# A change to a kernel

A Trainium2 kernel in Tile for eight cores. Each change is traced through the code before it is run; then its result is given, and at the end why.

## The inputs

From the reference program:

~~~python
kernel_name = 'mk_conv_seq_d2_conv_nchw512_367a32'
~~~

The reference program's inputs, by name, type and shape, before any split over the cores:

~~~text
x: bfloat16 [8, 512, 32, 32]
L0_conv_gn1_scale: bfloat16 [512]
L0_conv_gn1_bias: bfloat16 [512]
L0_conv_w_qkv: bfloat16 [1536, 512]
L0_conv_b_qkv: bfloat16 [1536]
L0_conv_w_proj: bfloat16 [512, 512]
L0_conv_b_proj: bfloat16 [512]
L0_conv_gn2_scale: bfloat16 [512]
L0_conv_gn2_bias: bfloat16 [512]
L1_conv_v_qkv: bfloat16 [1536, 512]
L1_conv_g_qkv: bfloat16 [1536]
L1_conv_v_out: bfloat16 [512, 512]
L1_conv_g_out: bfloat16 [512]
~~~

## The kernel

This version passes the check below.

~~~python
import ml_dtypes
import numpy as np
from concourse import mybir
from concourse.libnrt import (
    PhysicalAddress,
    get_dma_mask_from_physical,
    logical_to_physical_core_id,
)
import concourse.bass as bass
BF = mybir.dt.bfloat16
F32 = mybir.dt.float32
ACTF = mybir.ActivationFunctionType
ALU = mybir.AluOpType
AX = mybir.AxisListType
ENG = mybir.EngineType
GROUPS8 = [list(range(8))]
RT2 = 2.0 ** -0.5
ALL = ("core_a", "core_b", "hbm")
QB = 2
def input_shard_spec():
    return {
        "x": (ALL, None, None, None),
        "L0_conv_w_proj": (ALL, None),
        "L1_conv_v_out": (ALL, None),
        "L1_conv_g_out": (ALL,),
    }
def kernel(tc, ins, outs):
    nc = tc.nc
    te, ve, se, ge, sy = nc.tensor, nc.vector, nc.scalar, nc.gpsimd, nc.sync
    out = outs[0]
    se.preload_act_table_set("natural_log_exp_and_others")
    ident_d = nc.inline_tensor(np.eye(128, dtype=ml_dtypes.bfloat16), "ident_c")
    bd = np.kron(np.eye(8), np.full((16, 16), 1.0 / 16.0)).astype(np.float32)
    bd_d = nc.inline_tensor(bd, "bdiag_c")
    from contextlib import ExitStack
    st = ExitStack()
    cp = st.enter_context(tc.sbuf_pool(name="persist", bufs=1))
    ps = st.enter_context(tc.psum_pool(name="psum", bufs=1))
    def ps_s(shape=(128, 2, 512), dt=F32, name="pss"):
        return ps.tile(list(shape), dt, name=name, tag="S", bufs=3)
    def ps_mm(shape=(128, 512), dt=F32, name="psmm"):
        return ps.tile(list(shape), dt, name=name, tag="mm", bufs=2)
    xb = cp.tile([128, 4, 1024], BF, name="xb")
    xv = ins["x"][:, :, :, :].rearrange("b (m p) h w -> p (b m) (h w)", p=128)
    wn = cp.tile([128, 4, 3, 512], BF, name="wn", tag="P", bufs=4)
    wv = ins["L0_conv_w_qkv"][:, :].rearrange(
        "(p two s j) c -> two p j s c", two=2, s=3, j=64
    )
    prow = cp.tile([20, 128], BF, name="prow")
    prow2 = cp.tile([25, 128], BF, name="prow2")
    ge.memset(prow2[:], 0.0)
    def rows(eng, t, name, off, n):
        eng.dma_start(out=t[off : off + n, :], in_=ins[name][:].rearrange("(m p) -> m p", p=128))
    def load_wn(eng, p):
        for two in range(2):
            eng.dma_start(out=wn[two * 64 : two * 64 + 64, p], in_=wv[two, p])
    ident = cp.tile([128, 128], BF, name="ident")
    sy.dma_start(out=xb[:, 0], in_=xv[:, 0])
    se.dma_start(out=ident[:], in_=ident_d[:, :])
    sy.dma_start(out=xb[:, 1], in_=xv[:, 1])
    rows(se, prow, "L0_conv_gn1_scale", 0, 4)
    sy.dma_start(out=xb[:, 2], in_=xv[:, 2])
    rows(se, prow, "L0_conv_gn1_bias", 4, 4)
    sy.dma_start(out=xb[:, 3], in_=xv[:, 3])
    bqv = ins["L0_conv_b_qkv"][:].rearrange("(p two s j) -> two p s j", two=2, s=3, j=64)
    for two in range(2):
        se.dma_start(out=prow[8:20, two * 64 : two * 64 + 64], in_=bqv[two])
    bdiag = cp.tile([128, 128], F32, name="bdiag")
    ge.dma_start(out=bdiag[:], in_=bd_d[:, :])
    load_wn(sy, 0)
    rows(ge, prow2, "L0_conv_b_proj", 0, 4)
    rows(ge, prow2, "L0_conv_gn2_scale", 4, 4)
    rows(ge, prow2, "L0_conv_gn2_bias", 8, 4)
    rows(ge, prow2, "L1_conv_g_qkv", 12, 12)
    ge.dma_start(out=prow2[24:25, 0:64], in_=ins["L1_conv_g_out"][:].rearrange("(a p) -> a p", a=1))
    for p in range(1, 4):
        load_wn(sy, p)
    vq = cp.tile([128, 12, 512], BF, name="vq", tag="vq")
    vqd = ins["L1_conv_v_qkv"][:, :].rearrange("(t p) c -> p t c", p=128)
    for q in range(3):
        sy.dma_start(out=vq[:, 4 * q : 4 * q + 4], in_=vqd[:, 4 * q : 4 * q + 4])
    vo = cp.tile([64, 512], BF, name="vo")
    sy.dma_start(out=vo[:], in_=ins["L1_conv_v_out"][:, :])
    wp = cp.tile([64, 512], BF, name="wp")
    sy.dma_start(out=wp[:], in_=ins["L0_conv_w_proj"][:, :])
    vsl = cp.tile([128, 12, 64], BF, name="vsl")
    pid = sy.partition_id()
    with nc.allow_non_contiguous_dma("column share"):
        sy.dma_start(out=vsl[:], in_=vqd[:, :, bass.ds(pid * 64, 64)])
    eps = cp.tile([128, 1], F32, name="eps")
    ge.memset(eps[:], 1e-5)
    tiny = cp.tile([128, 1], F32, name="tiny")
    ge.memset(tiny[:], 1e-30)
    ones = cp.tile([128, 128], BF, name="ones")
    ge.memset(ones[:], 1.0)
    man = st.enter_context(tc.manual_schedule(engines={ENG.PE}))
    wT = cp.tile([128, 2, 4, 4, 128], BF, name="wT", tag="wT")
    wvT = cp.tile([128, 4, 512], BF, name="wvT", tag="wvT")
    def tr_q(p, s, eng=None):
        pt = ps_mm((128, 4, 128), BF, "ptw")
        for k in range(4):
            te.transpose(pt[:, k], wn[:, p, s, k * 128 : k * 128 + 128], ident[:])
        dst = wT[:, s, p] if s < 2 else wvT[:, :, p * 128 : p * 128 + 128]
        if eng == "act":
            se.copy(dst, pt[:])
        else:
            ve.tensor_copy(dst, pt[:])
    wz = cp.tile([128, 512], BF, name="wz", tag="own")
    ve.memset(wz[:], 0.0)
    def warm(n):
        pw = ps_mm(name="pwarm")
        for _ in range(n):
            te.matmul(pw[:], wz[:, 0:128], wz[:], start=True, stop=True)
    warm(12)
    tr_q(0, 1, "act")
    tr_q(0, 0, "act")
    prm = cp.tile([128, 20], F32, name="prm")
    ptp = ps_mm((128, 20), BF, "ptprm")
    te.transpose(ptp[:], prow[:], ident[0:20, 0:20])
    ve.tensor_copy(prm[:], ptp[:])
    prm2 = cp.tile([128, 25], F32, name="prm2")
    def tr_prm2():
        ptp = ps_mm((128, 25), BF, "ptprm")
        te.transpose(ptp[:], prow2[:], ident[0:25, 0:25])
        ve.tensor_copy(prm2[:], ptp[:])
    def bq(p, s):
        return prm[:, 8 + 3 * p + s : 9 + 3 * p + s]
    def gn_affine(sts, gamma, beta, tag, shift=None):
        n = len(sts)
        pg = ps_mm((128, 4, 2), F32, "pg")
        for i, s_ in enumerate(sts):
            te.matmul(
                pg[:].rearrange("p m s -> p (m s)"),
                bdiag[:],
                s_[:].rearrange("p m s -> p (m s)"),
                start=(i == 0),
                stop=(i == n - 1),
            )
        gm = cp.tile([128, 4, 2], F32, name="gm" + tag)
        ve.tensor_scalar(gm[:], pg[:], 1.0 / n, None, op0=ALU.mult)
        var = cp.tile([128, 4], F32, name="var" + tag)
        ve.tensor_mul(var[:], gm[:, :, 0], gm[:, :, 0])
        ve.tensor_sub(var[:], gm[:, :, 1], var[:])
        rs = cp.tile([128, 4], F32, name="rs" + tag)
        se.activation(rs[:], var[:], ACTF.Ln, bias=eps[:])
        se.activation(rs[:], rs[:], ACTF.Exp, scale=-0.5)
        if shift is not None:
            ve.tensor_sub(gm[:, :, 0], gm[:, :, 0], shift)
        a = cp.tile([128, 4], F32, name="ga" + tag)
        ve.tensor_mul(a[:], rs[:], gamma)
        b = cp.tile([128, 4], F32, name="gb" + tag)
        ve.tensor_mul(b[:], gm[:, :, 0], a[:])
        ve.tensor_sub(b[:], beta, b[:])
        return a, b
    def bn_finish(bst_m, st2_m, shift=None):
        mv = cp.tile([128, 2], F32, name="mv", tag="mv", bufs=4)
        ve.bn_aggr(mv[:], bst_m)
        if shift is None:
            ve.tensor_copy(st2_m[:, 0:1], mv[:, 0:1])
        else:
            ve.tensor_add(st2_m[:, 0:1], mv[:, 0:1], shift)
        ve.scalar_tensor_tensor(
            st2_m[:, 1:2], st2_m[:, 0:1], st2_m[:, 0:1], mv[:, 1:2], op0=ALU.mult, op1=ALU.add
        )
    st2 = cp.tile([128, 4, 2], F32, name="st2a")
    bst = cp.tile([128, 4, 2, 6], F32, name="bsta")
    junk = cp.tile([128, 1024], BF, name="junk", tag="aT")
    se.activation(junk[:], xb[:, 1], ACTF.Copy, scale=1.0 / 1024, accum_out=st2[:, 1, 0:1])
    se.activation(junk[:], xb[:, 1], ACTF.Square, scale=1.0 / 32, accum_out=st2[:, 1, 1:2])
    for m in (0, 2, 3):
        for h in range(2):
            ve.bn_stats(bst[:, m, h], xb[:, m, h * 512 : h * 512 + 512])
        bn_finish(bst[:, m].rearrange("p a b -> p (a b)"), st2[:, m])
    warm(4)
    a1, b1 = gn_affine([st2], prm[:, 0:4], prm[:, 4:8], "1")
    warm(2)
    hn = cp.tile([128, 4, 1024], BF, name="hn", tag="hn")
    for h in range(2):
        for m in (3, 0, 1, 2):
            hs = slice(h * 512, h * 512 + 512)
            if m == 3:
                se.activation(hn[:, m, hs], xb[:, m, hs], ACTF.Identity, bias=b1[:, m : m + 1], scale=a1[:, m : m + 1])
            else:
                ve.tensor_scalar(
                    hn[:, m, hs], xb[:, m, hs], a1[:, m : m + 1], b1[:, m : m + 1], op0=ALU.mult, op1=ALU.add
                )
    qk = cp.tile([128, 2, 4, 1024], BF, name="qk", tag="qk")
    V = cp.tile([128, 8, 8, 65], BF, name="V")
    ge.memset(V[:, :, :, 64:65], 1.0)
    aT = cp.tile([128, 8, 512], BF, name="aT", tag="aT")
    ac = cp.tile([128, 4, 1024], BF, name="ac", tag="ac")
    zall = cp.tile([128, 2, 8, 4], F32, name="zall")
    def proj_qk(s, p, h):
        pm = ps_mm()
        for k in (0, 1, 2, 3):
            te.matmul(
                pm[:], wT[:, s, p, k], hn[:, k, h * 512 : h * 512 + 512],
                start=(k == 0), stop=(k == 3),
            )
        ve.tensor_scalar(
            qk[:, s, p, h * 512 : h * 512 + 512], pm[:], bq(p, s), None, op0=ALU.add
        )
    def proj_v(stile):
        pm = ps_mm()
        for k in range(4):
            te.matmul(
                pm[:], hn[:, k, stile * 128 : stile * 128 + 128], wvT[:, k],
                start=(k == 0), stop=(k == 3),
            )
        ve.tensor_copy(V[:, stile, :, 0:64], pm[:].rearrange("p (h j) -> p h j", j=64))
    Pt = {}
    def unit(half, p, s8):
        if s8 == 0:
            Pt[half, p] = cp.tile([128, 8, 2, 512], BF, name="P", tag="P", bufs=4)
        P = Pt[half, p]
        hs = slice(half * 512, half * 512 + 512)
        S = ps_s()
        for hd in range(2):
            pr = slice(hd * 64, hd * 64 + 64)
            te.matmul(
                S[:, hd], qk[pr, 1, p, s8 * 128 : s8 * 128 + 128], qk[pr, 0, p, hs],
                start=True, stop=True,
            )
        se.activation(P[:, s8], S[:], ACTF.Exp, scale=0.125)
    def attn_v(half, p, hd):
        P = Pt[half, p]
        h = 2 * p + hd
        av = ps_mm((128, 4, 65), name="av")
        for tt in range(4):
            for s8 in range(8):
                te.matmul(
                    av[:, tt], P[:, s8, hd, tt * 128 : tt * 128 + 128], V[:, s8, h],
                    start=(s8 == 0), stop=(s8 == 7),
                )
        ve.tensor_copy(zall[:, half, h], av[:, :, 64])
        rz = cp.tile([128, 4], F32, name="rz", tag="rz", bufs=4)
        ve.reciprocal(rz[:], zall[:, half, h])
        ve.tensor_mul(
            aT[:, half * 4 : half * 4 + 4, h * 64 : h * 64 + 64],
            av[:, :, 0:64],
            rz[:].unsqueeze(2).broadcast_to([128, 4, 64]),
        )
    def a_tr(half, p):
        pt = ps_mm((128, 4, 128), BF, "pta")
        for i in range(4):
            te.transpose(pt[:, i], aT[:, half * 4 + i, p * 128 : p * 128 + 128], ident[:])
        ve.tensor_scalar(
            ac[:, p, half * 512 : half * 512 + 512], pt[:].rearrange("p a b -> p (a b)"),
            bq(p, 2), None, op0=ALU.add,
        )
    every = cp.tile([128, 4, 4, 512], BF, name="every")
    def wcol(kind, k, m):
        return every[:, kind, k, m * 128 : m * 128 + 128]
    o1 = cp.tile([128, 4, 512], BF, name="o1")
    bst2 = cp.tile([128, 4, 2, 6], F32, name="bstb")
    st2h = [cp.tile([128, 4, 2], F32, name=f"st2b{h}") for h in range(2)]
    def proj_mm(pm, half, m, ks):
        for k in ks:
            te.matmul(
                pm, wcol(3, k, m), ac[:, k, half * 512 : half * 512 + 512],
                start=(k == 0), stop=(k == 3),
            )
    def proj_h0(m):
        pm = ps_mm()
        proj_mm(pm[:], 0, m, range(4))
        ve.bn_stats(bst2[:, m, 0], pm[:])
        ve.tensor_copy(o1[:, m], pm[:])
        bn_finish(bst2[:, m, 0], st2h[0][:, m], prm2[:, m : m + 1])
    own = cp.tile([128, 4, 4, 64], BF, name="own", tag="own")
    rw = cp.tile([128, 13], F32, name="rw")
    rw2 = cp.tile([128, 12], F32, name="rw2")
    rqk = cp.tile([128, 4], F32, name="rqk")
    vsg = cp.tile([128, 12, 64], BF, name="vsg")
    bstw = cp.tile([128, 13, 6], F32, name="bstw")
    mvw = cp.tile([128, 13, 2], F32, name="mvw")
    ge.memset(mvw[:], 1.0)
    def fold_st(t):
        if t < 12:
            ve.bn_stats(bstw[:, t], vq[:, t])
            ve.bn_aggr(mvw[:, t], bstw[:, t])
        else:
            ve.bn_stats(bstw[0:64, 12], vo[:])
            ve.bn_aggr(mvw[0:64, 12], bstw[0:64, 12])
    def fold_prep():
        ss = cp.tile([128, 13], F32, name="ssw")
        ve.tensor_mul(ss[:], mvw[:, :, 0], mvw[:, :, 0])
        ve.tensor_add(ss[:], ss[:], mvw[:, :, 1])
        se.activation(rw[:], ss[:], ACTF.Ln, scale=512.0)
        se.activation(rw[:], rw[:], ACTF.Exp, scale=-0.5)
        ve.tensor_mul(rw[:], rw[:], prm2[:, 12:25])
        ve.tensor_scalar(vo[:], vo[:], rw[0:64, 12:13], None, op0=ALU.mult)
        ve.tensor_mul(rw2[:], rw[:, 0:12], rw[:, 0:12])
        ve.tensor_mul(rqk[:], rw[:, 0:4], rw[:, 4:8])
        ve.tensor_mul(vsg[:], vsl[:], rw2[:].unsqueeze(2).broadcast_to([128, 12, 64]))
        ve.tensor_mul(vsl[:, 0:4], vsl[:, 0:4], rqk[:].unsqueeze(2).broadcast_to([128, 4, 64]))
    woT = cp.tile([128, 4, 64], BF, name="woT")
    def fold_tr():
        pt = ps_mm((128, 2, 4, 64), BF, "ptf")
        for k in range(4):
            te.transpose(pt[:, 0, k], vo[:, k * 128 : k * 128 + 128], ident[0:64, 0:64])
            te.transpose(pt[:, 1, k], wp[:, k * 128 : k * 128 + 128], ident[0:64, 0:64])
        ve.tensor_mul(woT[:], pt[:, 0], rw[:, 8:12].unsqueeze(2).broadcast_to([128, 4, 64]))
        ve.tensor_copy(own[:, 3], pt[:, 1])
    def fold_ab():
        pm = ps_mm((128, 2, 4, 64), name="pab")
        for k in range(4):
            ks = slice(k * 128, k * 128 + 128)
            for o in range(4):
                te.matmul(pm[:, 0, k], vq[:, 4 + o, ks], vsl[:, o], start=(o == 0), stop=(o == 3))
        for k in range(4):
            ks = slice(k * 128, k * 128 + 128)
            for o in range(4):
                te.matmul(pm[:, 1, k], vq[:, 8 + o, ks], woT[:, o], start=(o == 0), stop=(o == 3))
        ve.tensor_copy(own[:, 0:2], pm[:])
    def fold_g():
        pm = ps_mm((128, 4, 64), name="pgg")
        for k in range(4):
            ks = slice(k * 128, k * 128 + 128)
            for i, o in enumerate(range(12)):
                te.matmul(pm[:, k], vq[:, o, ks], vsg[:, o], start=(i == 0), stop=(i == 11))
        ve.tensor_copy(own[:, 2], pm[:])
    def fold_gather():
        with tc.collective(replica_groups=GROUPS8, shared_outs=[every[:]], sems=1) as cc:
            (recv,) = cc.sems
            for q in range(2):
                cc.remote_dma_broadcast_einops(
                    every[:, 2 * q : 2 * q + 2].rearrange("p a k (r j) -> p (a k) r j", r=8),
                    own[:, 2 * q : 2 * q + 2].rearrange("p a k j -> p (a k) j"),
                    remote_sem=recv, repeat="R p f j -> S p f R j",
                )
            cc.wait_inc(recv, 32, acquire=[every[:]])
        for k in range(3):
            ve.tensor_scalar(
                every[:, 2, k, 128 * k + 128 :], every[:, 2, k, 128 * k + 128 :], 2.0, None, op0=ALU.mult
            )
    F = {i: [] for i in range(8)}
    def add(i, cost, fn, *a):
        F[i].append((cost, lambda: fn(*a)))
    def add_qk(i, p):
        if p > 0:
            add(i, 0.27, tr_q, p, 1, "act" if p == 1 else None)
            add(i, 0.27, tr_q, p, 0, "act" if p == 1 else None)
        add(i, 1.05, proj_qk, 1, p, 0)
        add(i, 1.05, proj_qk, 0, p, 0)
        add(i, 1.05, proj_qk, 1, p, 1)
    def add_av(i, h, p):
        add(i, 1.05, attn_v, h, p, 0)
        add(i, 1.05, attn_v, h, p, 1)
        return lambda: add(i, 0.27, a_tr, h, p)
    add(0, 1.05, proj_qk, 1, 0, 1)
    add_qk(0, 1)
    for pp in range(4):
        add(0, 0.27, tr_q, pp, 2, "act")
    add(0, 1.05, proj_v, 0)
    add(0, 0.0, tr_prm2)
    for t in range(4):
        add(0, 0.0, fold_st, t)
    add_qk(1, 2)
    for s8 in (1, 2, 3):
        add(1, 1.05, proj_v, s8)
        add(1, 0.0, fold_st, 2 * s8 + 2)
        add(1, 0.0, fold_st, 2 * s8 + 3)
    add_qk(2, 3)
    for s8 in (4, 5, 6):
        add(2, 1.05, proj_v, s8)
        add(2, 0.0, fold_st, s8 + 6)
    add(2, 0.0, fold_prep)
    add(3, 1.05, proj_v, 7)
    add(3, 1.05, proj_qk, 0, 0, 1)
    add(3, 0.5, fold_tr)
    add(3, 1.2, fold_ab)
    add(3, 1.8, fold_g)
    add(3, 0.0, fold_gather)
    f = add_av(3, 0, 0)
    f()
    f1 = add_av(4, 0, 1)
    add(4, 1.05, proj_qk, 0, 1, 1)
    f1()
    f = add_av(4, 0, 2)
    f()
    f1 = add_av(5, 0, 3)
    add(5, 1.05, proj_qk, 0, 2, 1)
    f1()
    f1 = add_av(5, 1, 0)
    f1()
    f1 = add_av(6, 1, 1)
    add(6, 1.05, proj_qk, 0, 3, 1)
    f1()
    add(6, 1.05, proj_h0, 0)
    add(6, 1.05, proj_h0, 1)
    f1 = add_av(7, 1, 2)
    add(7, 1.05, proj_h0, 2)
    f1()
    add(7, 1.05, proj_h0, 3)
    proj_qk(1, 0, 0)
    proj_qk(0, 0, 0)
    blocks = [(h, p) for h in range(2) for p in range(4)]
    seq = [(i, s8) for i in range(8) for s8 in range(8)]
    flat = []
    for i in range(8):
        tot = sum(c for c, _ in F[i])
        cum = 0.0
        for c, fn in F[i]:
            cum += c
            flat.append((8 * i + 8 * cum / tot, i, fn))
    j = 0
    for b in range(0, 64, QB):
        bl = seq[b : b + QB]
        while j < len(flat) and flat[j][1] < bl[0][0]:
            flat[j][2]()
            j += 1
        for i, s8 in bl:
            unit(*blocks[i], s8)
        while j < len(flat) and flat[j][0] <= b + QB + 0.5:
            flat[j][2]()
            j += 1
    while j < len(flat):
        flat[j][2]()
        j += 1
    pj = [ps_s() for _ in range(2)]
    for m in range(4):
        proj_mm(pj[m // 2][:, m % 2], 1, m, range(3))
    attn_v(1, 3, 0)
    attn_v(1, 3, 1)
    a_tr(1, 3)
    bp32 = cp.tile([128, 1], F32, name="bp32")
    junk = cp.tile([128, 512], BF, name="junk2")
    bp512 = cp.tile([128, 1], F32, name="bp512")
    ge.tensor_scalar(bp512[:], prm2[:, 0:1], 1.0 / 512, None, op0=ALU.mult)
    ge.tensor_scalar(bp32[:], prm2[:, 0:1], 512.0 ** -0.5, None, op0=ALU.mult)
    for mp in range(2):
        for m in (2 * mp, 2 * mp + 1):
            proj_mm(pj[mp][:, m % 2], 1, m, (3,))
        for m in (2 * mp, 2 * mp + 1):
            if m == 0:
                se.activation(
                    junk[:, 0:512], pj[0][:, 0], ACTF.Identity, scale=1.0 / 512, bias=bp512[:],
                    accum_out=st2h[1][:, 0, 0:1],
                )
                se.activation(
                    junk[:, 0:512], pj[0][:, 0], ACTF.Square, scale=512.0 ** -0.5, bias=bp32[:],
                    accum_out=st2h[1][:, 0, 1:2],
                )
            else:
                ve.bn_stats(bst2[:, m, 1], pj[mp][:, m % 2])
                bn_finish(bst2[:, m, 1], st2h[1][:, m], prm2[:, m : m + 1])
    a2, b2 = gn_affine(st2h, prm2[:, 4:8], prm2[:, 8:12], "2", shift=prm2[:, 0:4])
    x1 = cp.tile([128, 4, 1024], BF, name="x1")
    t1 = cp.tile([128, 4, 512], BF, name="t1", tag="wvT")
    for m in range(4):
        if m == 3:
            se.activation(o1[:, m], o1[:, m], ACTF.Identity, bias=b2[:, m : m + 1], scale=a2[:, m : m + 1])
        else:
            ve.tensor_scalar(o1[:, m], o1[:, m], a2[:, m : m + 1], b2[:, m : m + 1], op0=ALU.mult, op1=ALU.add)
        ve.tensor_add(x1[:, m, 0:512], o1[:, m], xb[:, m, 0:512])
    for m in range(4):
        se.activation(t1[:, m], pj[m // 2][:, m % 2], ACTF.Identity, bias=b2[:, m : m + 1], scale=a2[:, m : m + 1])
        ve.tensor_add(x1[:, m, 512:1024], t1[:, m], xb[:, m, 512:1024])
    xu = cp.tile([128, 4, 1024], BF, name="xu", tag="hn")
    rb = cp.tile([128, 1024], F32, name="rb")
    rp = cp.tile([128, 8], F32, name="rp")
    rps = cp.tile([128, 8], F32, name="rps")
    Vm = cp.tile([128, 8, 512], BF, name="Vm", tag="vq")
    wj = cp.tile([128, 4, 1024], BF, name="wj", tag="wT")
    e4 = cp.tile([128, 1], F32, name="e4")
    ge.memset(e4[:], 1e-4)
    def rms_chain(dst, src, n, tag):
        ln = cp.tile([128, n], F32, name="lnr" + tag, tag="lnr%d" % n, bufs=2)
        se.activation(ln[:], src, ACTF.Ln, scale=1.0 / 1536, bias=tiny[:])
        se.activation(ln[:], ln[:], ACTF.Exp, scale=0.5)
        if n > 8:
            se.activation(ln[:], ln[:], ACTF.Ln, bias=e4[:])
            se.activation(dst, ln[:], ACTF.Exp, scale=-1.0)
        else:
            ve.tensor_scalar(ln[:], ln[:], 1e-4, None, op0=ALU.add)
            ve.reciprocal(dst, ln[:])
    def g_mm(h, mp):
        hs = slice(h * 512, h * 512 + 512)
        pm = ps_s()
        for mm in range(2):
            m = 2 * mp + mm
            for k in range(m + 1):
                te.matmul(pm[:, mm], wcol(2, k, m), x1[:, k, hs], start=(k == 0), stop=(k == m))
        ve.tensor_mul(xu[:, 2 * mp : 2 * mp + 2, hs], pm[:], x1[:, 2 * mp : 2 * mp + 2, hs])
    def ones_mm(h):
        hs = slice(h * 512, h * 512 + 512)
        prb = ps_mm()
        for m in range(4):
            te.matmul(prb[:], ones[:], xu[:, m, hs], start=(m == 0), stop=(m == 3))
        pr = ps_mm((128, 4), F32, "prp")
        for t in range(4):
            for m in range(4):
                te.matmul(
                    pr[:, t : t + 1], xu[:, m, h * 512 + t * 128 : h * 512 + t * 128 + 128], ones[:, 0:1],
                    start=(m == 0), stop=(m == 3),
                )
        rms_chain(rb[:, hs], prb[:], 512, f"b{h}")
        rms_chain(rp[:, 4 * h : 4 * h + 4], pr[:], 4, f"p{h}")
    def v_mm(j2):
        pm = ps_s()
        for jj in range(2):
            j = 2 * j2 + jj
            for k in range(4):
                te.matmul(
                    pm[:, jj], x1[:, k, j * 128 : j * 128 + 128], every[:, 1, k],
                    start=(k == 0), stop=(k == 3),
                )
        se.activation(Vm[:, 2 * j2 : 2 * j2 + 2], pm[:], ACTF.Copy, scale=RT2)
    def w_mm(h, cp2):
        hs = slice(h * 512, h * 512 + 512)
        pm = ps_s()
        for cc_ in range(2):
            c1 = 2 * cp2 + cc_
            for k in range(4):
                te.matmul(pm[:, cc_], wcol(0, k, c1), x1[:, k, hs], start=(k == 0), stop=(k == 3))
        ve.tensor_mul(
            wj[:, 2 * cp2 : 2 * cp2 + 2, hs], pm[:], rb[:, hs].unsqueeze(1).broadcast_to([128, 2, 512])
        )
    g_mm(0, 0)
    g_mm(0, 1)
    v_mm(0)
    v_mm(1)
    g_mm(1, 0)
    ones_mm(0)
    g_mm(1, 1)
    v_mm(2)
    ones_mm(1)
    w_mm(0, 0)
    w_mm(0, 1)
    w_mm(1, 0)
    w_mm(1, 1)
    ve.tensor_scalar(rps[:], rp[:], 512.0 ** -0.5, None, op0=ALU.mult)
    y = cp.tile([128, 4, 4, 256], BF, name="y", tag="qk")
    PTs = [cp.tile([128, 8, 256], BF, name="PT", tag="PT", bufs=2) for _ in range(4)]
    Pes = {}
    def s_mm(it):
        S = ps_s((128, 1024))
        for h in range(2):
            for k in range(4):
                te.matmul(
                    S[:, h * 512 : h * 512 + 512], x1[:, k, it * 128 : it * 128 + 128],
                    wj[:, k, h * 512 : h * 512 + 512], start=(k == 0), stop=(k == 3),
                )
        mx = cp.tile([128, 1], F32, name="mx", tag="mx", bufs=4)
        ve.reduce_max(mx[:], S[:], axis=AX.X)
        nm = cp.tile([128, 1], F32, name="nm", tag="nm", bufs=4)
        ve.tensor_scalar(nm[:], mx[:], rps[:, it : it + 1], -1.0, op0=ALU.mult, op1=ALU.mult)
        Pe = cp.tile([128, 1024], BF, name="Pe", tag="Pe", bufs=3)
        zz = cp.tile([128, 1], F32, name="zz", tag="zz", bufs=4)
        se.activation(Pe[:], S[:], ACTF.Exp, bias=nm[:], scale=rps[:, it : it + 1], accum_out=zz[:])
        rz = cp.tile([128, 1], F32, name="rz1", tag="rz1", bufs=4)
        ve.reciprocal(rz[:], zz[:])
        ve.scalar_tensor_tensor(Pe[:], Pe[:], rz[:], rb[:], op0=ALU.mult, op1=ALU.mult)
        Pes[it] = Pe
    def t_mm(it):
        Pe = Pes[it]
        pt = ps_mm((128, 8, 128), BF, "ptp")
        for j in range(8):
            te.transpose(pt[:, j], Pe[:, j * 128 : j * 128 + 128], ident[:])
        col = (it % 2) * 128
        se.copy(PTs[it // 2][:, :, col : col + 128], pt[:])
    def pv(c):
        PT = PTs[c]
        for mh in range(2):
            pm = ps_mm((128, 2, 256))
            ms = slice(2 * mh, 2 * mh + 2)
            for mm in range(2):
                m = mh * 2 + mm
                for j in range(8):
                    te.matmul(pm[:, mm], Vm[:, j, m * 128 : m * 128 + 128], PT[:, j], start=(j == 0), stop=(j == 7))
                if c == 3:
                    ve.scalar_tensor_tensor(
                        y[:, c, m], x1[:, m, c * 256 : c * 256 + 256], RT2, pm[:, mm], op0=ALU.mult, op1=ALU.add
                    )
            if c < 3:
                ve.scalar_tensor_tensor(
                    y[:, c, ms], x1[:, ms, c * 256 : c * 256 + 256], RT2, pm[:], op0=ALU.mult, op1=ALU.add
                )
    v_mm(3)
    s_mm(0)
    s_mm(1)
    s_mm(2)
    t_mm(0)
    s_mm(3)
    t_mm(1)
    s_mm(4)
    pv(0)
    t_mm(2)
    s_mm(5)
    t_mm(3)
    s_mm(6)
    pv(1)
    t_mm(4)
    s_mm(7)
    t_mm(5)
    t_mm(6)
    pv(2)
    t_mm(7)
    pv(3)
    stage = [cp.tile([128, 7, 4, 256], BF, name=f"stage{c}", tag="P", bufs=4) for c in range(4)]
    ov = out[:, :, :, :].rearrange("b (m p) h w -> p b m (h w)", p=128)
    pieces = [(0, 0, 4), (1, 0, 4), (2, 0, 4)] + [(3, m, m + 1) for m in range(4)]
    with tc.collective(replica_groups=GROUPS8, shared_outs=[s[:] for s in stage], sems=len(pieces)) as cc:
        for arm in tc.SwitchCoreId([ENG.Pool, ENG.SP], n=128):
            r = arm.logical % 8
            base = arm.logical - r
            def phys(k, base=base, arm=arm):
                return logical_to_physical_core_id(base + k, arm.node_id_4, trn_type="TRN2")
            dphys = phys(0)
            pa = PhysicalAddress.from_phys(dphys, node_id=arm.node_id_4)
            if r == 0:
                cc.wait_entry_barrier(synchronizes=[s[:] for s in stage])
            for i, (c, m0, m1) in enumerate(pieces):
                cs = slice(c * 256, c * 256 + 256)
                if r:
                    cc.remote_dma(
                        stage[c][:, r - 1, m0:m1], y[:, c, m0:m1], remote_sem=cc.sems[i], pid=pa.pnc,
                        routing_id=pa.rid,
                        dma_engine_mask=get_dma_mask_from_physical(arm.pa.phys, dphys),
                    )
                else:
                    tot = sum(bin(get_dma_mask_from_physical(phys(s), dphys)).count("1") for s in range(1, 8))
                    sy.dma_start(out=ov[:, 0, m0:m1, cs], in_=y[:, c, m0:m1])
                    cc.wait_inc(cc.sems[i], tot, acquire=[stage[c][:, :, m0:m1]])
                    sy.dma_start(out=ov[:, 1:8, m0:m1, cs], in_=stage[c][:, :, m0:m1])
    st.close()
~~~

## The check

Each version is built for the chip and then run in the instruction-level simulator with its race detector on. The run must end, and the outputs must be finite and agree with the reference within bounds. A version can fail by a data race, a semaphore race, a deadlock, NaN or inf, wrong values, a read of memory that it has not written, or a refusal by the build. The simulator fills memory that was never written with NaN and refuses most reads of bytes that still belong to an earlier tile. Tile gives a tile its slot at its first write; tiles of one tag take their slots in the order in which the code first writes them, while other ready work may be reordered; a deadlock over slots is found when the kernel is built.

## Change 1, to the kernel above

~~~diff
--- before.py
+++ after.py
@@ -112,12 +112,18 @@
         for _ in range(n):
             te.matmul(pw[:], wz[:, 0:128], wz[:], start=True, stop=True)
     warm(12)
-    tr_q(0, 1, "act")
-    tr_q(0, 0, "act")
+    def tr_pre(p):
+        pt = ps_s((128, 4, 4, 128), BF, "ptpre")
+        for s in (1, 0, 2):
+            for k in range(4):
+                te.transpose(pt[:, s, k], wn[:, p, s, k * 128 : k * 128 + 128], ident[:])
+        se.copy(wT[:, 0:2, p], pt[:, 0:2])
+        ve.tensor_copy(wvT[:, :, p * 128 : p * 128 + 128], pt[:, 2])
     prm = cp.tile([128, 20], F32, name="prm")
     ptp = ps_mm((128, 20), BF, "ptprm")
     te.transpose(ptp[:], prow[:], ident[0:20, 0:20])
     ve.tensor_copy(prm[:], ptp[:])
+    tr_pre(0)
     prm2 = cp.tile([128, 25], F32, name="prm2")
     def tr_prm2():
         ptp = ps_mm((128, 25), BF, "ptprm")
@@ -136,20 +142,20 @@
                 start=(i == 0),
                 stop=(i == n - 1),
             )
-        gm = cp.tile([128, 4, 2], F32, name="gm" + tag)
-        ve.tensor_scalar(gm[:], pg[:], 1.0 / n, None, op0=ALU.mult)
         var = cp.tile([128, 4], F32, name="var" + tag)
-        ve.tensor_mul(var[:], gm[:, :, 0], gm[:, :, 0])
-        ve.tensor_sub(var[:], gm[:, :, 1], var[:])
+        mu = cp.tile([128, 4], F32, name="mu" + tag)
+        ve.tensor_scalar(mu[:], pg[:, :, 0], 1.0 / n, None, op0=ALU.mult)
+        ve.tensor_mul(var[:], mu[:], mu[:])
+        ve.scalar_tensor_tensor(var[:], pg[:, :, 1], 1.0 / n, var[:], op0=ALU.mult, op1=ALU.subtract)
         rs = cp.tile([128, 4], F32, name="rs" + tag)
         se.activation(rs[:], var[:], ACTF.Ln, bias=eps[:])
         se.activation(rs[:], rs[:], ACTF.Exp, scale=-0.5)
         if shift is not None:
-            ve.tensor_sub(gm[:, :, 0], gm[:, :, 0], shift)
+            ve.tensor_sub(mu[:], mu[:], shift)
         a = cp.tile([128, 4], F32, name="ga" + tag)
         ve.tensor_mul(a[:], rs[:], gamma)
         b = cp.tile([128, 4], F32, name="gb" + tag)
-        ve.tensor_mul(b[:], gm[:, :, 0], a[:])
+        ve.tensor_mul(b[:], mu[:], a[:])
         ve.tensor_sub(b[:], beta, b[:])
         return a, b
     def bn_finish(bst_m, st2_m, shift=None):
@@ -171,9 +177,9 @@
         for h in range(2):
             ve.bn_stats(bst[:, m, h], xb[:, m, h * 512 : h * 512 + 512])
         bn_finish(bst[:, m].rearrange("p a b -> p (a b)"), st2[:, m])
-    warm(4)
     a1, b1 = gn_affine([st2], prm[:, 0:4], prm[:, 4:8], "1")
-    warm(2)
+    warm(3)
+    tr_pre(1)
     hn = cp.tile([128, 4, 1024], BF, name="hn", tag="hn")
     for h in range(2):
         for m in (3, 0, 1, 2):
@@ -336,62 +342,87 @@
     F = {i: [] for i in range(8)}
     def add(i, cost, fn, *a):
         F[i].append((cost, lambda: fn(*a)))
-    def add_qk(i, p):
-        if p > 0:
-            add(i, 0.27, tr_q, p, 1, "act" if p == 1 else None)
-            add(i, 0.27, tr_q, p, 0, "act" if p == 1 else None)
-        add(i, 1.05, proj_qk, 1, p, 0)
-        add(i, 1.05, proj_qk, 0, p, 0)
-        add(i, 1.05, proj_qk, 1, p, 1)
-    def add_av(i, h, p):
-        add(i, 1.05, attn_v, h, p, 0)
-        add(i, 1.05, attn_v, h, p, 1)
-        return lambda: add(i, 0.27, a_tr, h, p)
-    add(0, 1.05, proj_qk, 1, 0, 1)
-    add_qk(0, 1)
-    for pp in range(4):
-        add(0, 0.27, tr_q, pp, 2, "act")
-    add(0, 1.05, proj_v, 0)
+    def qk_(i, s, p, h):
+        add(i, 1.05, proj_qk, s, p, h)
+    def tr_(i, p, s):
+        add(i, 0.27, tr_q, p, s, "act" if s == 2 else None)
+    def v_(i, s8):
+        add(i, 1.05, proj_v, s8)
+    def st_(i, *ts):
+        for t in ts:
+            add(i, 0.0, fold_st, t)
+    def av_(i, h, p, hd):
+        add(i, 1.05, attn_v, h, p, hd)
+    def at_(i, h, p):
+        add(i, 0.27, a_tr, h, p)
+    def pj_(i, m):
+        add(i, 1.05, proj_h0, m)
+    qk_(0, 1, 0, 1)
+    tr_(0, 2, 2)
+    qk_(0, 1, 1, 0)
+    tr_(0, 3, 2)
+    qk_(0, 0, 1, 0)
+    tr_(0, 2, 1)
+    qk_(0, 1, 1, 1)
+    tr_(0, 2, 0)
+    v_(0, 0)
+    tr_(0, 3, 1)
+    v_(0, 1)
+    tr_(0, 3, 0)
     add(0, 0.0, tr_prm2)
-    for t in range(4):
-        add(0, 0.0, fold_st, t)
-    add_qk(1, 2)
-    for s8 in (1, 2, 3):
-        add(1, 1.05, proj_v, s8)
-        add(1, 0.0, fold_st, 2 * s8 + 2)
-        add(1, 0.0, fold_st, 2 * s8 + 3)
-    add_qk(2, 3)
-    for s8 in (4, 5, 6):
-        add(2, 1.05, proj_v, s8)
-        add(2, 0.0, fold_st, s8 + 6)
+    qk_(1, 1, 2, 0)
+    qk_(1, 0, 2, 0)
+    st_(1, 0, 1)
+    v_(1, 2)
+    qk_(1, 1, 2, 1)
+    st_(1, 2, 3)
+    v_(1, 3)
+    st_(1, 4, 5)
+    v_(1, 4)
+    qk_(2, 1, 3, 0)
+    st_(2, 6, 7)
+    qk_(2, 0, 3, 0)
+    st_(2, 8, 9)
+    v_(2, 5)
+    qk_(2, 1, 3, 1)
+    st_(2, 10, 11)
+    v_(2, 6)
+    st_(2, 12)
     add(2, 0.0, fold_prep)
-    add(3, 1.05, proj_v, 7)
-    add(3, 1.05, proj_qk, 0, 0, 1)
+    v_(3, 7)
+    qk_(3, 0, 0, 1)
+    av_(3, 0, 0, 0)
+    av_(3, 0, 0, 1)
     add(3, 0.5, fold_tr)
+    at_(3, 0, 0)
     add(3, 1.2, fold_ab)
     add(3, 1.8, fold_g)
     add(3, 0.0, fold_gather)
-    f = add_av(3, 0, 0)
-    f()
-    f1 = add_av(4, 0, 1)
-    add(4, 1.05, proj_qk, 0, 1, 1)
-    f1()
-    f = add_av(4, 0, 2)
-    f()
-    f1 = add_av(5, 0, 3)
-    add(5, 1.05, proj_qk, 0, 2, 1)
-    f1()
-    f1 = add_av(5, 1, 0)
-    f1()
-    f1 = add_av(6, 1, 1)
-    add(6, 1.05, proj_qk, 0, 3, 1)
-    f1()
-    add(6, 1.05, proj_h0, 0)
-    add(6, 1.05, proj_h0, 1)
-    f1 = add_av(7, 1, 2)
-    add(7, 1.05, proj_h0, 2)
-    f1()
-    add(7, 1.05, proj_h0, 3)
+    qk_(4, 0, 1, 1)
+    av_(4, 0, 1, 0)
+    av_(4, 0, 1, 1)
+    qk_(4, 0, 2, 1)
+    at_(4, 0, 1)
+    av_(5, 0, 2, 0)
+    av_(5, 0, 2, 1)
+    qk_(5, 0, 3, 1)
+    at_(5, 0, 2)
+    av_(5, 0, 3, 0)
+    av_(5, 0, 3, 1)
+    av_(6, 1, 0, 0)
+    at_(6, 0, 3)
+    av_(6, 1, 0, 1)
+    pj_(6, 0)
+    at_(6, 1, 0)
+    av_(6, 1, 1, 0)
+    av_(6, 1, 1, 1)
+    pj_(6, 1)
+    at_(6, 1, 1)
+    av_(7, 1, 2, 0)
+    pj_(7, 2)
+    av_(7, 1, 2, 1)
+    pj_(7, 3)
+    at_(7, 1, 2)
     proj_qk(1, 0, 0)
     proj_qk(0, 0, 0)
     blocks = [(h, p) for h in range(2) for p in range(4)]
@@ -417,34 +448,41 @@
     while j < len(flat):
         flat[j][2]()
         j += 1
-    pj = [ps_s() for _ in range(2)]
-    for m in range(4):
-        proj_mm(pj[m // 2][:, m % 2], 1, m, range(3))
+    bp512 = cp.tile([128, 1], F32, name="bp512")
+    ge.tensor_scalar(bp512[:], prm2[:, 0:1], 1.0 / 512, None, op0=ALU.mult)
+    bp32 = cp.tile([128, 1], F32, name="bp32")
+    ge.tensor_scalar(bp32[:], prm2[:, 0:1], 512.0 ** -0.5, None, op0=ALU.mult)
+    pj = []
+    for m in range(2):
+        pj.append(ps_s(name="pj")[:, 0])
+        proj_mm(pj[m], 1, m, range(3))
     attn_v(1, 3, 0)
     attn_v(1, 3, 1)
+    pj.append(ps_s(name="pj")[:, 0])
+    proj_mm(pj[2], 1, 2, range(3))
     a_tr(1, 3)
-    bp32 = cp.tile([128, 1], F32, name="bp32")
-    junk = cp.tile([128, 512], BF, name="junk2")
-    bp512 = cp.tile([128, 1], F32, name="bp512")
-    ge.tensor_scalar(bp512[:], prm2[:, 0:1], 1.0 / 512, None, op0=ALU.mult)
-    ge.tensor_scalar(bp32[:], prm2[:, 0:1], 512.0 ** -0.5, None, op0=ALU.mult)
-    for mp in range(2):
-        for m in (2 * mp, 2 * mp + 1):
-            proj_mm(pj[mp][:, m % 2], 1, m, (3,))
-        for m in (2 * mp, 2 * mp + 1):
-            if m == 0:
-                se.activation(
-                    junk[:, 0:512], pj[0][:, 0], ACTF.Identity, scale=1.0 / 512, bias=bp512[:],
-                    accum_out=st2h[1][:, 0, 0:1],
-                )
-                se.activation(
-                    junk[:, 0:512], pj[0][:, 0], ACTF.Square, scale=512.0 ** -0.5, bias=bp32[:],
-                    accum_out=st2h[1][:, 0, 1:2],
-                )
-            else:
-                ve.bn_stats(bst2[:, m, 1], pj[mp][:, m % 2])
-                bn_finish(bst2[:, m, 1], st2h[1][:, m], prm2[:, m : m + 1])
+    pj.append(ps_mm(name="pj3")[:])
+    proj_mm(pj[3], 1, 3, range(3))
+    for m in range(4):
+        proj_mm(pj[m], 1, m, (3,))
+    warm(5)
+    jk = cp.tile([128, 512], BF, name="junk2")
+    se.activation(
+        jk[:], pj[0], ACTF.Identity, scale=1.0 / 512, bias=bp512[:], accum_out=st2h[1][:, 0, 0:1]
+    )
+    se.activation(
+        jk[:], pj[0], ACTF.Square, scale=512.0 ** -0.5, bias=bp32[:], accum_out=st2h[1][:, 0, 1:2]
+    )
+    mv3 = cp.tile([128, 3, 2], F32, name="mv3")
+    for m in range(1, 4):
+        ve.bn_stats(bst2[:, m, 1], pj[m])
+        ve.bn_aggr(mv3[:, m - 1], bst2[:, m, 1])
+    ve.tensor_add(st2h[1][:, 1:4, 0], mv3[:, :, 0], prm2[:, 1:4])
+    sq3 = cp.tile([128, 3], F32, name="sq3")
+    ve.tensor_mul(sq3[:], st2h[1][:, 1:4, 0], st2h[1][:, 1:4, 0])
+    ve.tensor_add(st2h[1][:, 1:4, 1], sq3[:], mv3[:, :, 1])
     a2, b2 = gn_affine(st2h, prm2[:, 4:8], prm2[:, 8:12], "2", shift=prm2[:, 0:4])
+    warm(4)
     x1 = cp.tile([128, 4, 1024], BF, name="x1")
     t1 = cp.tile([128, 4, 512], BF, name="t1", tag="wvT")
     for m in range(4):
@@ -454,7 +492,7 @@
             ve.tensor_scalar(o1[:, m], o1[:, m], a2[:, m : m + 1], b2[:, m : m + 1], op0=ALU.mult, op1=ALU.add)
         ve.tensor_add(x1[:, m, 0:512], o1[:, m], xb[:, m, 0:512])
     for m in range(4):
-        se.activation(t1[:, m], pj[m // 2][:, m % 2], ACTF.Identity, bias=b2[:, m : m + 1], scale=a2[:, m : m + 1])
+        se.activation(t1[:, m], pj[m], ACTF.Identity, bias=b2[:, m : m + 1], scale=a2[:, m : m + 1])
         ve.tensor_add(x1[:, m, 512:1024], t1[:, m], xb[:, m, 512:1024])
     xu = cp.tile([128, 4, 1024], BF, name="xu", tag="hn")
     rb = cp.tile([128, 1024], F32, name="rb")
@@ -533,6 +571,7 @@
     y = cp.tile([128, 4, 4, 256], BF, name="y", tag="qk")
     PTs = [cp.tile([128, 8, 256], BF, name="PT", tag="PT", bufs=2) for _ in range(4)]
     Pes = {}
+    PeA = cp.tile([128, 4, 1024], BF, name="PeA", tag="ac")
     def s_mm(it):
         S = ps_s((128, 1024))
         for h in range(2):
@@ -545,12 +584,12 @@
         ve.reduce_max(mx[:], S[:], axis=AX.X)
         nm = cp.tile([128, 1], F32, name="nm", tag="nm", bufs=4)
         ve.tensor_scalar(nm[:], mx[:], rps[:, it : it + 1], -1.0, op0=ALU.mult, op1=ALU.mult)
-        Pe = cp.tile([128, 1024], BF, name="Pe", tag="Pe", bufs=3)
+        Pe = PeA[:, it % 4]
         zz = cp.tile([128, 1], F32, name="zz", tag="zz", bufs=4)
-        se.activation(Pe[:], S[:], ACTF.Exp, bias=nm[:], scale=rps[:, it : it + 1], accum_out=zz[:])
+        se.activation(Pe, S[:], ACTF.Exp, bias=nm[:], scale=rps[:, it : it + 1], accum_out=zz[:])
         rz = cp.tile([128, 1], F32, name="rz1", tag="rz1", bufs=4)
         ve.reciprocal(rz[:], zz[:])
-        ve.scalar_tensor_tensor(Pe[:], Pe[:], rz[:], rb[:], op0=ALU.mult, op1=ALU.mult)
+        ve.scalar_tensor_tensor(Pe, Pe, rz[:], rb[:], op0=ALU.mult, op1=ALU.mult)
         Pes[it] = Pe
     def t_mm(it):
         Pe = Pes[it]
@@ -559,47 +598,26 @@
             te.transpose(pt[:, j], Pe[:, j * 128 : j * 128 + 128], ident[:])
         col = (it % 2) * 128
         se.copy(PTs[it // 2][:, :, col : col + 128], pt[:])
-    def pv(c):
-        PT = PTs[c]
-        for mh in range(2):
-            pm = ps_mm((128, 2, 256))
-            ms = slice(2 * mh, 2 * mh + 2)
-            for mm in range(2):
-                m = mh * 2 + mm
-                for j in range(8):
-                    te.matmul(pm[:, mm], Vm[:, j, m * 128 : m * 128 + 128], PT[:, j], start=(j == 0), stop=(j == 7))
-                if c == 3:
-                    ve.scalar_tensor_tensor(
-                        y[:, c, m], x1[:, m, c * 256 : c * 256 + 256], RT2, pm[:, mm], op0=ALU.mult, op1=ALU.add
-                    )
-            if c < 3:
-                ve.scalar_tensor_tensor(
-                    y[:, c, ms], x1[:, ms, c * 256 : c * 256 + 256], RT2, pm[:], op0=ALU.mult, op1=ALU.add
-                )
+    def pv(c, m):
+        pm = ps_mm((128, 256))
+        for j in range(8):
+            te.matmul(pm[:], Vm[:, j, m * 128 : m * 128 + 128], PTs[c][:, j], start=(j == 0), stop=(j == 7))
+        ve.scalar_tensor_tensor(
+            y[:, c, m], x1[:, m, c * 256 : c * 256 + 256], RT2, pm[:], op0=ALU.mult, op1=ALU.add
+        )
     v_mm(3)
-    s_mm(0)
-    s_mm(1)
-    s_mm(2)
-    t_mm(0)
-    s_mm(3)
-    t_mm(1)
-    s_mm(4)
-    pv(0)
-    t_mm(2)
-    s_mm(5)
-    t_mm(3)
-    s_mm(6)
-    pv(1)
-    t_mm(4)
-    s_mm(7)
-    t_mm(5)
-    t_mm(6)
-    pv(2)
-    t_mm(7)
-    pv(3)
+    for step in (
+        "S0 S1 S2 T0 S3 T1 S4 00 01 T2 02 03 S5 T3 S6 10 11 T4 12 13 T5 S7 20 21 T6 22 T7 23 30 31 32 33"
+    ).split():
+        if step[0] == "S":
+            s_mm(int(step[1]))
+        elif step[0] == "T":
+            t_mm(int(step[1]))
+        else:
+            pv(int(step[0]), int(step[1]))
     stage = [cp.tile([128, 7, 4, 256], BF, name=f"stage{c}", tag="P", bufs=4) for c in range(4)]
     ov = out[:, :, :, :].rearrange("b (m p) h w -> p b m (h w)", p=128)
-    pieces = [(0, 0, 4), (1, 0, 4), (2, 0, 4)] + [(3, m, m + 1) for m in range(4)]
+    pieces = [(0, 0, 4), (1, 0, 4), (2, 0, 2), (2, 2, 4)] + [(3, m, m + 1) for m in range(4)]
     with tc.collective(replica_groups=GROUPS8, shared_outs=[s[:] for s in stage], sems=len(pieces)) as cc:
         for arm in tc.SwitchCoreId([ENG.Pool, ENG.SP], n=128):
             r = arm.logical % 8
@@ -622,5 +640,6 @@
                     tot = sum(bin(get_dma_mask_from_physical(phys(s), dphys)).count("1") for s in range(1, 8))
                     sy.dma_start(out=ov[:, 0, m0:m1, cs], in_=y[:, c, m0:m1])
                     cc.wait_inc(cc.sems[i], tot, acquire=[stage[c][:, :, m0:m1]])
-                    sy.dma_start(out=ov[:, 1:8, m0:m1, cs], in_=stage[c][:, :, m0:m1])
+                    for a, b in [(m0, m1)] if m1 - m0 != 2 else [(m0, m0 + 1), (m0 + 1, m1)]:
+                        sy.dma_start(out=ov[:, 1:8, a:b, cs], in_=stage[c][:, :, a:b])
     st.close()
~~~

### Trace

1. The hunks, in order.
 - Hunk 1: `tr_pre(p)` replaces the two early `tr_q(0, ...)` calls. It uses one tag "S" PSUM tile and writes `wT[:, 0:2, p]` and `wvT`.
 - Hunk 2: `gn_affine` drops `gm` for `mu` and reads `pg` directly.
 - Hunk 3: `warm(4)` and `warm(2)` become `warm(3)` and `tr_pre(1)`.
 - Hunk 4: the filler lists F[0] to F[7] are reordered.
 - Hunk 5: `pj` becomes three "S" tiles and one "mm" tile, `warm(5)` and `warm(4)` are added late, and `mv3` and `sq3` are new.
 - Hunk 6: `t1` reads `pj[m]`.
 - Hunks 7 and 8: `PeA` (tag "ac") replaces the "Pe" tiles.
 - Hunk 9: `pv(c, m)` works per m under a step string.
 - Hunks 9 and 10: eight pieces, and the store of two-m pieces is split.

2. `tr_pre`: `ps_s((128, 4, 4, 128), BF, ...)` is 4·4·128·2 = 4096 bytes, two banks, equal to the F32 (2, 512) tile of the tag. Index s takes 1024 bytes, so s = 0 and 1 lie in the first bank and s = 2 in the second. Does clearing by a later transpose harm an earlier one? Nothing accumulates here; the Trainium skill's PSUM page says that clearing touches bits and leaves data. `se.copy(wT[:, 0:2, p], pt[:, 0:2])` has shapes [128, 2, 4, 128] on both sides. `pt[:, 2]` is [128, 4, 128], matching the `wvT` slice. Every copied s is written by `for s in (1, 0, 2)`. Closed.

3. `gn_affine`: `ve.scalar_tensor_tensor(var[:], pg[:, :, 1], 1.0 / n, var[:], ..., op1=ALU.subtract)` gives E/n − mu². It has one PSUM tensor input and one SBUF input, which is legal for the Vector engine. `b` uses `mu` after the shift, as it used `gm[:, :, 0]`. The arithmetic is the same.

4. Fillers: are all operands traced before use?
 - F[0] totals 4·1.05 + 6·0.27 for the rest plus 2·1.05, that is 7.92 (q/k four times, V twice, transposes six times). The first, `qk_(0, 1, 0, 1)`, sits at 8·1.05/7.92 = 1.06, under the 2.5 of the first batch, so units with s8 ≥ 4 have their keys.
 - Column blocks 0 and 1 of `wvT` come from `tr_pre`, and 2 and 3 from `tr_(0, 2, 2)` and `tr_(0, 3, 2)`, all ahead of `v_(0, 0)`.
 - Block 4 needs q(0, 0, 1), in F[3]. Blocks 5 and 6 need q(0, 1, 1) and q(0, 2, 1), in F[4]. Block 7 needs q(0, 3, 1), in F[5].
 - `v_(3, 7)` precedes the first `av_`. All thirteen `fold_st` indices precede `fold_prep`.

5. Tag "P": `wn` holds one of four slots, and P(0,0) to P(0,2) take the rest. P(0,3) at block 3 needs `wn` released; its last reader is now in F[0]. P(1,0) at block 4 needs `av_(3, 0, 0, *)`, flushed in block 3 by `flat[j][0] <= b + QB + 0.5`. P(1,1) needs the F[4] pair, and P(1,2) and P(1,3) the F[5] pairs. Closed.

6. `pj`: three "S" tiles of three, and `pj[3]` in one of two "mm" slots. Each open accumulation has its own bank, so the `start` of one clears nothing of another. `ac[:, 0:3]` for half 1 comes from `at_(6, 1, 0)`, `at_(6, 1, 1)` and `at_(7, 1, 2)`, and k = 3 from `a_tr(1, 3)`. With `pj[3]` held, pwarm, pg and pwarm go through the other "mm" slot one after another; pwarm has no reader and pg is freed by Vector reads. `g_mm(0, 0)` takes the slot freed by `se.activation(t1[:, 0], pj[0], ...)`, which waits on no later PE work. No PSUM cycle here.

7. The late `warm(5)` and `warm(4)`: what do they read? `te.matmul(pw[:], wz[:, 0:128], wz[:], start=True, stop=True)` reads `wz`, declared `wz = cp.tile([128, 512], BF, name="wz", tag="own")`. The pool is `cp`, opened with `bufs=1`, and the line gives no `bufs`. The other tile of the tag is `own = cp.tile([128, 4, 4, 64], BF, name="own", tag="own")`. So 1024-byte `wz` and 2048-byte `own` share one slot.

8. Before the change, the last call was `warm(2)` ahead of `hn`, so `wz` could be released long before `fold_tr`. The diff edits neither declaration. Now the last accessors of `wz` are `warm(5)` and `warm(4)`, after all F lists are flushed.

9. Could `own` get its slot regardless? Its first write is `ve.tensor_copy(own[:, 3], pt[:, 1])` in `fold_tr` (F[3]). The slot frees only when every accessor of `wz` has run, `warm(4)` included. Could those matmuls be moved ahead? `tc.manual_schedule(engines={ENG.PE})` keeps PE in code order, so they stay behind `proj_mm(pj[m], 1, m, (3,))` and `proj_h0`.

10. Do those PE instructions need `own`? `proj_mm` reads `wcol(3, k, m)`, which is `every[:, 3, ...]`. `every` is filled by `cc.remote_dma_broadcast_einops` from `own[:, 2 * q : 2 * q + 2]`, behind `cc.wait_inc(recv, 32, acquire=[every[:]])`. The chain is: write of `own` → release of `wz` → `warm(5)` and `warm(4)` on PE → earlier PE `proj_h0` matmuls → `every` → gather → write of `own`. That is a cycle.

11. Is there an escape through PSUM alone? `fold_tr`'s "ptf" tile is also stuck, since the copy to `own` is its reader; later "mm" tiles soon run out of the two slots. This only tightens the same cycle. No second buffer of tag "own" exists to break it.

12. `PeA`, tag "ac": 4·1024 bf16, the size of `ac`, whose last reads are the k = 3 matmuls ahead of `S0`. Slot it % 4: S4 follows T0, S5 follows T1, S6 follows T2, S7 follows T3. Closed by the string.

13. `PT` with two buffers: T4 opens PT2 after 00 to 03, and T6 opens PT3 after 10 to 13. Each 2x follows T5 and each 3x follows T7. Sound.

14. Statistics: `mv3[:, m - 1]` is filled for m = 1..3 before the adds. Index 0 of `st2h[1]` comes from the two activations. `bp512` and `bp32` read `prm2`, written in F[0]. Complete.

15. Pieces: (2, 0, 2) and (2, 2, 4) raise `sems=len(pieces)` to 8, each used by its own index. The split store covers m0..m1 once, after its wait. Sound.

16. Weighing: the only fault is the single slot of tag "own", held by `wz` until PE instructions that themselves need `own`. It holds on every schedule and is met at scheduling, before any simulated read, so the stale-tile refusal comes second. The forecast is a slot deadlock found by the build.

Verdict before the run: it deadlocks (chance of passing: 3 in 100).

### Result

The version deadlocked.

~~~text
concourse.bass_interp.DeadlockException: Deadlock detected!
Tile own_265 (needed by I-684, InstTensorCopy from kernel.py::309) is waiting for a slot of tag 'own' (without tag= or offset=, a tile's tag is its name) of pool 'persist' (bufs=1); all of that tag's slots are held by wz_153.
Tile pgg_733 (needed by I-734, InstMatmult from kernel.py::326) is waiting for a slot of tag 'mm' of pool 'psum' (bufs=2); all of that tag's slots are held by pab_691, ptf_674.
If the tiles on a line above must be live at the same time, raise bufs= for their tag or give some of them another tag.
Core 0, ins I-735, InstMatmult from kernel.py::326 deadlocked waiting for instruction I-734, InstMatmult from kernel.py::326 to start in instruction I-735
Core 0, ins I-736, InstMatmult from kernel.py::326 deadlocked waiting for instruction I-735, InstMatmult from kernel.py::326 to start in instruction I-736
Core 0, ins I-744, InstMatmult from kernel.py::326 deadlocked waiting for instruction I-743, InstMatmult from kernels/tile_own_8
~~~

## Trying a fix

Steps 7 to 10 found this fault: own_265, first written by I-684, waits for the one slot of tag 'own', held by wz_153. The pgg_733 line is step 11's consequence, and the message is cut after it. The repair must separate the two lifetimes while keeping the late warm calls, so `wz` gets its own tag.

~~~diff
--- before.py
+++ after.py
@@ -106,5 +106,5 @@
         else:
             ve.tensor_copy(dst, pt[:])
-    wz = cp.tile([128, 512], BF, name="wz", tag="own")
+    wz = cp.tile([128, 512], BF, name="wz")
     ve.memset(wz[:], 0.0)
     def warm(n):
~~~

With `wz` under its own name as tag, `own` is written in `fold_tr` without waiting for `warm(4)`, and ptf and pab then drain for pgg. The price is 1024 bytes per partition, while the change removed three 2048-byte "Pe" buffers, so space should hold. What remains is a fault the build never reached, in the two "mm" slots beside `pj[3]`, the `PeA` reuse or the eighth semaphore; none was found in the code. Chance of passing: 91 in 100.

The patched version passed the check.

The pass confirms that a separate tag for `wz` ends the slot deadlock and that 1024 more bytes per partition fit. It does not prove any single hunk alone, and the patched version was not run on a chip. The patch cures the fault and adds no order; it gives up the shared space of `wz` and `own`, and no part of the change. Giving `own` the new tag instead would serve as well.

## Why change 1 failed

A tile of a tag with one slot can be first written only after the last access of the tile that holds the slot. If that last access stands, on an engine kept in code order, behind work that waits for the new tile, no order exists. Part of the rule is in the check's text on slots: a tile gets its slot at its first write, and a deadlock over slots is found when the kernel is built. The single slot comes from the `bufs=1` of the pool "persist", since neither declaration gives a `bufs` of its own. Before the change the last reader of `wz` was `warm(2)`, ahead of the projections and of `fold_tr`, so the slot was free in time.

On a chip. The build stops while the instructions are being ordered, so no program exists and nothing reaches a chip.

The trace in hindsight. Steps 7 to 10 decided it, and they hold: one slot for two tiles, the last `wz` readers moved behind all fillers, and PE kept in code order. Step 11 foresaw the shortage of "mm" slots, and the message shows that it already halts PE in `fold_g`.

The message bears out steps 7 to 9 and 11. The loop through `every` in step 10 rests on the code, since PE halts ahead of `proj_h0`. The patched version's pass agrees with steps 5, 6 and 12 to 15, in the simulator only and for all hunks together.

To carry over. When a change adds a later access of an early tile, look up that tile's tag and `bufs`, and find the tile of the tag that must take over its slot. Check whether the new access has to come after the first write of that tile, through data, through other slots or through the order of an engine kept in code order.
